# A change to a kernel

A Trainium2 kernel in Tile for eight cores. Each change is traced through the code before it is run; then its result is given, and at the end why.

## The inputs

From the reference program:

~~~python
kernel_name = 'mk_adaln_d1_jaxref_r8_8e0eb6'
~~~

The reference program's inputs, by name, type and shape, before any split over the cores:

~~~text
L0_attn_x: bfloat16 [8, 512, 128]
L0_attn_Wq: bfloat16 [128, 128]
L0_attn_bq: bfloat16 [128]
L0_attn_Wk: bfloat16 [128, 128]
L0_attn_bk: bfloat16 [128]
L0_attn_Wv: bfloat16 [128, 128]
L0_attn_bv: bfloat16 [128]
L0_attn_Wo: bfloat16 [128, 128]
L0_attn_bo: bfloat16 [128]
L0_attn_Wpk: bfloat16 [128, 128]
L0_attn_bpk: bfloat16 [128]
L0_attn_Wpq: bfloat16 [128, 128]
L0_attn_bpq: bfloat16 [128]
L0_attn_rel_emb: bfloat16 [128, 128]
L0_ffn_gate_w: bfloat16 [8, 128]
L0_ffn_expert_gate: bfloat16 [8, 352, 128]
L0_ffn_expert_up: bfloat16 [8, 352, 128]
L0_ffn_expert_down: bfloat16 [8, 128, 352]
L0_ffn_shared_gate: bfloat16 [352, 128]
L0_ffn_shared_up: bfloat16 [352, 128]
L0_ffn_shared_down: bfloat16 [128, 352]
L0_c: bfloat16 [8, 128]
L0_wmod: bfloat16 [128, 768]
~~~

## The kernel

This version passes the check below.

~~~python
import math
import numpy as np
import ml_dtypes
import concourse.bass as bass
import concourse.tile as tile
from concourse import mybir
from concourse.kernels.custom_comms.mesh import tile_mesh_allgather_device
BF = mybir.dt.bfloat16
F32 = mybir.dt.float32
AF = mybir.ActivationFunctionType
ALU = mybir.AluOpType
S = 1.0 / math.sqrt(24.0)
EPS = 1e-5
CORES = ("core_a", "core_b", "hbm")
G8 = [list(range(8))]
def input_shard_spec():
    return {"L0_attn_x": (CORES, None, None), "L0_c": (CORES, None)}
def _consts():
    p = np.arange(128)
    c = np.zeros((128, NC16), np.float32)
    c[:, 0:128] = np.eye(128)
    for w_ in range(2):
        z = c[:, 128 + 256 * w_:384 + 256 * w_].reshape(128, 16, 16)
        z[p, p // 8, p % 8] = 1.0
    c[:, 640:656] = (p[:, None] // 8 == np.arange(16)[None, :])
    f = c[:, 656:]
    f[:, 0:16] = (15 - p[:, None] // 8 == np.arange(16)[None, :])
    for j in range(2):
        for v in range(3):
            rows = p % 16 < 8
            if v < 2:
                rows = rows | (p % 16 == 8 + 2 * v) | (p % 16 == 9 + 2 * v)
            f[:, 16 + 3 * j + v] = ((p // 16) % 2 == j) & rows
    f[:, 22] = ((p % 16 == 8) | (p % 16 == 10))
    f[:, 23] = ((p % 16 == 9) | (p % 16 == 11))
    f[:, 24] = -0.5
    f[:, 25] = np.where(p < 32, 1.0, 0.0)
    f[:, 26] = np.where(p < 32, 0.0, 1.0)
    f[:, 32:40] = np.arange(8)[None, :]
    for r in range(128):
        f[32 * (r // 32) + 8, 40 + r] = 1.0
    return c.astype(ml_dtypes.bfloat16)
NC16 = 656 + 168
FAR = [(0, 192, 448, 0, 0), (2, 448, 512, 0, 0), (1, 320, 512, 0, 0), (2, 0, 192, 64, 1), (1, 0, 64, 192, 1), (3, 64, 320, 0, 1)]
BAND = [(0, 448, 512, 0, 0), (2, 192, 448, 0, 2), (0, 0, 192, 64, 2), (3, 320, 512, 0, 2), (1, 64, 320, 0, 2), (3, 0, 64, 192, 1)]
E = 384
def kernel(tc, ins, outs):
    nc = tc.nc
    out = outs[0]
    V, A, PE, GP, SP = nc.vector, nc.scalar, nc.tensor, nc.gpsimd, nc.sync
    c16d = nc.inline_tensor(_consts(), name="c16d")
    with tc.sbuf_pool(name="sb", bufs=1) as sb, tc.sbuf_pool(name="wk", bufs=3) as wk, \
            tc.psum_pool(name="pss", bufs=3) as pss, tc.psum_pool(name="psw", bufs=2) as psw, \
            tc.tile_pool(name="dr", bufs=1, space=bass.MemoryType.DRAM) as drp, tc.manual_schedule():
        def S2():
            return pss.tile([128, 2, 512], F32, tag="s", name="s")
        def W(dt=F32):
            return psw.tile([128, 512], dt, tag="w", name="w")
        def bias(i, n, eng):
            eng.dma_start(out=brow[:, i, :], in_=ins["L0_attn_" + n].rearrange("(o d) -> o d", o=1))
        nat = {n: sb.tile([128, 128], BF, name="nat" + n) for n in ("Wpk", "Wpq", "rel_emb", "Wq", "Wk", "Wv", "Wo")}
        def ldw(n, eng):
            eng.dma_start(out=nat[n][:], in_=ins["L0_attn_" + n][:, :])
        xt = sb.tile([128, 4, 128], BF, name="xt")
        brow = sb.tile([1, 6, 128], BF, name="brow")
        c16 = sb.tile([128, NC16], BF, name="c16")
        ccol = sb.tile([128, 1], BF, name="ccol")
        wmod = sb.tile([128, 768], BF, name="wmod")
        gwn = sb.tile([8, 128], BF, name="gwn")
        SP.dma_start(out=xt[:], in_=ins["L0_attn_x"][0].rearrange("(p t) d -> p t d", t=4))
        A.dma_start(out=c16[:], in_=c16d[:, :])
        ldw("rel_emb", SP)
        A.dma_start(out=ccol[:], in_=ins["L0_c"][:, :].rearrange("o k -> k o"))
        ldw("Wpk", SP)
        A.dma_start(out=wmod[:], in_=ins["L0_wmod"][:, :])
        ldw("Wpq", SP)
        ldw("Wq", SP)
        ldw("Wk", SP)
        ldw("Wv", SP)
        ldw("Wo", SP)
        bias(4, "bv", SP)
        bias(5, "bo", SP)
        SP.dma_start(out=gwn[:], in_=ins["L0_ffn_gate_w"][:, :])
        bias(2, "bpk", GP)
        bias(3, "bpq", GP)
        bias(0, "bq", GP)
        bias(1, "bk", GP)
        ident = c16[:, 0:128]
        ones = sb.tile([1, 512], BF, name="ones")
        wrm = sb.tile([128, 512], BF, name="wrm")
        V.memset(wrm[:], 0.0)
        V.memset(ones[:], 1.0)
        def warm(n):
            pw = W()
            for i in range(n):
                PE.matmul(pw[:], wrm[:, 0:128], wrm[:], start=True, stop=True)
        warm(10)
        cf = sb.tile([128, 40], F32, name="cf")
        V.tensor_copy(cf[:], c16[:, 656:696])
        sm = cf[:, 0:16]
        V.tensor_scalar(cf[:, 25:26], cf[:, 25:26], S, cf[:, 26:27], op0=ALU.mult, op1=ALU.add)
        fmask = cf[:, 16:22]
        mva = sb.tile([128, 4, 2], F32, name="mva")
        mvb = sb.tile([128, 4, 2], F32, name="mvb")
        bst = sb.tile([128, 8, 6], F32, name="bst")
        rsa = sb.tile([128, 4], F32, name="rsa")
        rsb = sb.tile([128, 4], F32, name="rsb")
        def rstd(mv, rs):
            V.tensor_scalar(rs[:], mv[:, :, 1], EPS, None, op0=ALU.add)
            GP.tensor_tensor(rs[:], rs[:], cf[:, 24:25].to_broadcast([128, 4]), op=ALU.pow)
        for t in range(4):
            V.bn_stats(bst[:, t, :], xt[:, t, :])
        for t in range(4):
            V.bn_aggr(mva[:, t, :], bst[:, t, :])
        rstd(mva, rsa)
        th = sb.tile([128, 1], F32, name="th")
        sc = sb.tile([128, 1], F32, name="sc")
        scb = sb.tile([128, 128], BF, name="scb")
        A.activation(th[:], ccol[:], AF.Tanh, scale=0.5)
        V.tensor_scalar(th[:], th[:], 1.0, 0.5, op0=ALU.add, op1=ALU.mult)
        V.tensor_tensor(sc[:], th[:], ccol[:], op=ALU.mult)
        V.tensor_copy(scb[:], sc[:, 0:1].to_broadcast([128, 128]))
        def tr(srcs):
            ps = W(BF)
            for i, s_ in enumerate(srcs):
                PE.transpose(ps[:, i * 128:(i + 1) * 128], s_, ident)
            return ps
        p1 = tr([nat["rel_emb"][:], nat["Wpk"][:], nat["Wpq"][:]])
        wpT = sb.tile([128, 3, 128], BF, name="wpT")
        A.copy(wpT[:], p1[:, 0:384].rearrange("p (a c) -> p a c", a=3))
        relT = wpT[:, 0, :]
        relR = sb.tile([128, 128], BF, name="relR")
        V.tensor_copy(relR[:, 0:1], p1[:, 127:128])
        V.tensor_copy(relR[:, 1:128], p1[:, 0:128][:, 126::-1])
        pm = W()
        for i in range(4):
            PE.matmul(pm[:, i:i + 1], brow[:, i, :], ones[:, 0:1], start=True, stop=True)
        for j, blk in enumerate((0, 1, 3, 4)):
            PE.matmul(pm[:, 4 + j:5 + j], wmod[:, blk * 128:(blk + 1) * 128], scb[:, 0:1], start=True, stop=True)
        warm(1)
        bmf = sb.tile([128, 10], F32, name="bmf")
        bcol = sb.tile([128, 2], BF, name="bcol")
        V.tensor_copy(bmf[:, 0:8], pm[:, 0:8])
        mcol = bmf[:, 4:8]
        ends = sb.tile([128, 4], F32, name="ends")
        ext = sb.tile([128, 2, E], BF, name="ext")
        dre = drp.tile([2, 128 * E], BF, name="dre")
        RT = [sb.tile([128, 16, E], BF, name=f"RT{w_}") for w_ in range(2)]
        RK, RQ = RT
        pt = S2()
        for w_ in range(2):
            PE.matmul(pt[:, w_, 0:128], wpT[:, 1 + w_, :], relT if w_ == 0 else relR[:], start=True, stop=True)
        pgt = [S2(), S2()]
        for b in range(4):
            for w_ in range(2):
                PE.matmul(pgt[b // 2][32 * w_:32 * w_ + 32, b % 2, :], ones[:, 0:32], brow[:, w_, :].unsqueeze(1).to_broadcast([1, 4, 128]),
                          start=True, stop=False, skip_group_check=True)
        V.tensor_scalar(bmf[:, 8:9], bmf[:, 3:4], S, None, op0=ALU.mult)
        for w_ in range(2):
            ps = pt[:, w_, 0:128]
            mul = (1.0, S)[w_]
            bc = bmf[:, 2 + w_:3 + w_]
            V.tensor_scalar(ends[:, 2 * w_:2 * w_ + 2], ps[:, 0:128:127] if w_ == 0 else ps[:, 127::-127], bc, mul, op0=ALU.add, op1=ALU.mult)
            V.tensor_tensor(c16[:, 128 + 256 * w_:384 + 256 * w_].rearrange("p (h e) -> p h e", e=16)[:, :, 9 - w_:12 - w_:2],
                            c16[:, 640:656].unsqueeze(2).to_broadcast([128, 16, 2]),
                            ends[:, 2 * w_:2 * w_ + 2].unsqueeze(1).to_broadcast([128, 16, 2]), op=ALU.mult)
        V.tensor_copy(bcol[:], bmf[:, 0:2])
        V.tensor_scalar(bmf[:, 5:8:2], bmf[:, 5:8:2], 1.0, None, op0=ALU.add)
        Zq, Zk = c16[:, 128:384], c16[:, 384:640]
        pz = W()
        PE.matmul(pz[:, 0:256], nat["Wq"][:], Zq, start=True, stop=True)
        PE.matmul(pz[:, 256:512], nat["Wk"][:], Zk, start=True, stop=True)
        pad = sb.tile([128, 2, 16, 16], BF, name="pad")
        A.copy(pad[:], pz[:].rearrange("p (w h e) -> p w h e", w=2, h=16))
        pcol = W()
        for w_ in range(2):
            for X in range(2):
                PE.matmul(pcol[:, 2 * w_ + X:2 * w_ + X + 1], (Zq, Zk)[w_][:, X * 128:X * 128 + 128], bcol[:, w_:w_ + 1], start=True, stop=True)
        col = sb.tile([128, 4], F32, name="col")
        xn = sb.tile([128, 4, 128], BF, name="xn")
        for t in range(4):
            V.tensor_scalar(xn[:, t, :], xt[:, t, :], mva[:, t, 0:1], rsa[:, t:t + 1], op0=ALU.subtract, op1=ALU.mult)
        ph = tr([xn[:, t, :] for t in range(4)])
        hT = sb.tile([128, 512], BF, name="hT")
        V.tensor_scalar(hT[:].rearrange("c (p t) -> c t p", t=4), ph[:].rearrange("c (t p) -> c t p", t=4),
                        mcol[:, 1:2], mcol[:, 0:1], op0=ALU.mult, op1=ALU.add)
        V.tensor_scalar(col[:, 0:2], pcol[:, 0:2], S, cf[:, 22:23], op0=ALU.mult, op1=ALU.add)
        V.tensor_scalar(col[:, 2:4], pcol[:, 2:4], cf[:, 23:24], None, op0=ALU.add)
        for w_ in range(2):
            ps = pt[:, w_, 0:128]
            lo, hi = (0, 1) if w_ == 0 else (3, 2)
            A.activation(ext[:, w_, 0:128], ends[:, lo:lo + 1].to_broadcast([128, 128]), AF.Copy)
            A.activation(ext[:, w_, 256:384], ends[:, hi:hi + 1].to_broadcast([128, 128]), AF.Copy)
            A.activation(ext[:, w_, 128:256], ps, AF.Identity, scale=(1.0, S)[w_], bias=bmf[:, (2, 8)[w_]:(3, 9)[w_]])
            SP.dma_start(out=dre[w_].rearrange("(d h c) -> h d c", d=8, h=16), in_=ext[:, w_, :])
        gp_ = sb.tile([128, 16, 16, 8], BF, tag="gp", name="gp_")[0:64]
        for b in range(16):
            for w_ in range(2):
                PE.matmul(pgt[b // 8][32 * w_:32 * w_ + 32, b // 4 % 2, b % 4 * 128:b % 4 * 128 + 128], hT[:, b:512:16], pad[:, w_, :, 0:8],
                          start=False, stop=True, skip_group_check=True)
        for b4 in range(4):
            o_ = gp_[:, :, 12 - 4 * b4:16 - 4 * b4, :][:, :, ::-1, :]
            i_ = pgt[b4 // 2][0:64, b4 % 2, :].rearrange("a (b h d) -> a h b d", b=4, h=16)
            if b4 // 2:
                A.activation(o_, i_, AF.Copy, scale=cf[0:64, 25:26])
            else:
                V.tensor_scalar(o_, i_, cf[0:64, 25:26], None, op0=ALU.mult)
        def table_read(w_, X):
            src = dre[w_]
            n = 8 * E if X == 0 else 8 * E - 16
            SP.dma_start(out=RT[w_][:].rearrange("p h x -> p (h x)")[:, X * 8 * E:X * 8 * E + n],
                         in_=bass.AP(src.tensor, src.offset + (1 - w_) + X * 8 * E, [[1, 16], [16 * E, 8], [1, n]]))
        for X in range(2):
            for w_ in range(2):
                table_read(w_, X)
        qx = [sb.tile([128, 512], BF, name=f"q{X}") for X in range(2)]
        kx = [sb.tile([128, 512], BF, name=f"k{X}") for X in range(2)]
        kv = [sb.tile([128, 6, 512], BF, name=f"kv{X}") for X in range(2)]
        pqk = [None, None]
        def proj(X):
            pqk[X] = (W(), W())
            for w_ in range(2):
                PE.matmul(pqk[X][w_][:], pad[:, w_, X * 8:X * 8 + 8, :].rearrange("p h c -> p (h c)"), hT[:], start=True, stop=True)
        proj(0)
        A.activation(qx[0][:], pqk[0][0][:], AF.Identity, scale=S, bias=col[:, 0:1])
        V.tensor_scalar(kx[0][:], pqk[0][1][:], col[:, 2:3], None, op0=ALU.add)
        for jv in (0, 1, 3, 4):
            V.tensor_scalar(kv[0][:, jv, :], kx[0][:], fmask[:, jv:jv + 1], None, op0=ALU.mult)
        MK = sb.tile([128, 48, 256], BF, tag="MK", name="MK")
        vaug = sb.tile([128, 4, 16, 32], BF, name="vaug")
        for z in range(4):
            GP.memset(MK[:, 16 + 4 * z:20 + 4 * z, :].rearrange("p s x -> p (s x)").bitcast(F32), 0.0)
        GP.memset(vaug[:].bitcast(F32), 0.0)
        GP.memset(vaug[:, :, :, 8:9], 1.0)
        P = sb.tile([128, 16, 1024], BF, tag="P", name="P")
        pbt = {}
        def qk(ps, X, i, pieces, last):
            g, j = i // 2, i % 2
            for ip, (kt, q0, q1, col_, v) in enumerate(pieces):
                c0 = (kt % 2) * 256 + col_
                yield lambda ip=ip, kt=kt, q0=q0, q1=q1, c0=c0, v=v: PE.matmul(
                    ps[:, kt // 2, c0:c0 + q1 - q0], kv[X][32 * g:32 * g + 32, 3 * j + v, kt * 128:kt * 128 + 128],
                    qx[X][32 * g:32 * g + 32, q0:q1], start=(ip < 2), stop=last, skip_group_check=True)
        def zipped(*gens):
            for fs in zip(*gens):
                for f in fs:
                    f()
        def exp_far(ps, X, i):
            A.activation(P[:, X * 8 + i, :], ps[:].rearrange("p b x -> p (b x)"), AF.Exp)
        def pos(ps, X, i):
            h = X * 8 + i
            if (X, i // 4) not in pbt:
                pbt[X, i // 4] = wk.tile([128, 4, 1024], BF, tag="pb", name="pb", bufs=2)
            for B in range(2):
                for jj in range(16):
                    kts = [k for k in (2 * B, 2 * B + 1) if 0 <= 8 * k - 4 + jj < 32]
                    a0 = 8 * kts[0] - 4 + jj
                    o_ = ps[:, B, :].rearrange("p (k w) -> p k w", k=2)[:, kts[0] - 2 * B:kts[-1] + 1 - 2 * B, 16 * jj:16 * jj + 16]
                    r_ = MQ[:, :, h * 32 + a0:h * 32 + a0 + 8 * (len(kts) - 1) + 1:8].rearrange("p b k -> p k b")
                    PE.matmul(o_, RK[:, h, 240 - 16 * jj:368 - 16 * jj], r_, start=False, stop=False, skip_group_check=True)
            for kt in range(4):
                w0, w1 = (64 if kt == 0 else 0), (192 if kt == 3 else 256)
                for s in range(2):
                    for c in range(4):
                        x0 = 112 - 32 * c - 16 * s
                        PE.matmul(ps[32 * c:32 * c + 32, kt // 2, (kt % 2) * 256 + w0:(kt % 2) * 256 + w1],
                                  MK[:, 16 * s:16 * s + 32, h * 16 + 4 * kt + c], RQ[:, h, x0 + w0:x0 + w1],
                                  start=False, stop=True, skip_group_check=True)
            A.activation(pbt[X, i // 4][:, i % 4, :], ps[:].rearrange("p b x -> p (b x)"), AF.Exp)
        def far2(X, i, i2):
            pa, pb = S2(), S2()
            zipped(qk(pa, X, i, FAR, True), qk(pb, X, i2, FAR, True))
            exp_far(pa, X, i)
            exp_far(pb, X, i2)
        def band_far(X, i, X2, i2):
            pa, pb = S2(), S2()
            zipped(qk(pa, X, i, BAND, False), qk(pb, X2, i2, FAR, True))
            exp_far(pb, X2, i2)
            pos(pa, X, i)
        def band2(X, i, i2):
            pa, pb = S2(), S2()
            zipped(qk(pa, X, i, BAND, False), qk(pb, X, i2, BAND, False))
            pos(pa, X, i)
            pos(pb, X, i2)
        C = sb.tile([128, 2, 512], BF, name="C")
        MQ = sb.tile([128, 16, 512], BF, tag="MQ", name="MQ")
        for w_ in range(2):
            pc_ = W(BF)
            for h in range(16):
                PE.transpose(pc_[:, h * 32:h * 32 + 32], gp_[32 * w_:32 * w_ + 32, h].rearrange("a b d -> a (b d)"),
                             ident[32 * w_:32 * w_ + 32, 32 * w_:32 * w_ + 32])
            if w_ == 0:
                V.tensor_copy(C[:, 0, :], pc_[:])
            else:
                V.tensor_copy(C[:, 1, :].rearrange("p (s x) -> p x s", s=2), pc_[:].rearrange("p (x s) -> p x s", s=2))
        p2 = tr([nat["Wv"][:]])
        wvT = sb.tile([128, 128], BF, name="wvT")
        V.tensor_copy(wvT[:], p2[:, 0:128])
        far2(0, 0, 2)
        def exp_q(X, b):
            V.tensor_scalar(MQ[:, b, X * 256:X * 256 + 256], C[:, 0, X * 256:X * 256 + 256], sm[:, b:b + 1], None, op0=ALU.mult)
        def exp_k(X, b, eng):
            o_, i_ = MK[:, b:b + 33:32, X * 128:X * 128 + 128], C[:, 1, :].rearrange("p (s x) -> p s x", s=2)[:, :, X * 128:X * 128 + 128]
            if eng is A:
                A.mul(o_, i_, sm[:, b:b + 1])
            else:
                eng.tensor_scalar(o_, i_, sm[:, b:b + 1], None, op0=ALU.mult)
        for b in range(16):
            exp_q(0, b)
        pv_ = W()
        PE.matmul(pv_[:], ones[:, 0:128], brow[:, 4, :].unsqueeze(1).to_broadcast([1, 4, 128]), start=True, stop=False, skip_group_check=True)
        for t in range(4):
            PE.matmul(pv_[:, t * 128:(t + 1) * 128], hT[:, t * 128:(t + 1) * 128], wvT[:], start=False, stop=True, skip_group_check=True)
        for b in range(6):
            exp_k(0, b, A)
        for jv in (2, 5):
            V.tensor_scalar(kv[0][:, jv, :], kx[0][:], fmask[:, jv:jv + 1], None, op0=ALU.mult)
        for b in range(6, 16):
            exp_k(0, b, V)
        V.tensor_copy(vaug[:, :, :, 0:8], pv_[:].rearrange("p (t h d) -> p t h d", t=4, d=8))
        proj(1)
        A.activation(qx[1][:], pqk[1][0][:], AF.Identity, scale=S, bias=col[:, 1:2])
        A.activation(kx[1][:], pqk[1][1][:], AF.Identity, bias=col[:, 3:4])
        for jv in (0, 1, 3, 4):
            V.tensor_scalar(kv[1][:, jv, :], kx[1][:], fmask[:, jv:jv + 1], None, op0=ALU.mult)
        for jv in (2, 5):
            V.tensor_scalar(kv[1][:, jv, :], kx[1][:], fmask[:, jv:jv + 1], None, op0=ALU.mult)
        for b in range(16):
            exp_q(1, b)
        for b in range(16):
            exp_k(1, b, V)
        wgT = sb.tile([128, 9 * 352], BF, name="wgT")
        wuT = sb.tile([128, 9 * 352], BF, name="wuT")
        wdT = sb.tile([128, 3, 9 * 128], BF, name="wdT")
        for dst, en, sn in ((wgT, "expert_gate", "shared_gate"), (wuT, "expert_up", "shared_up")):
            SP.dma_start_transpose(out=dst[:, 0:2816], in_=ins["L0_ffn_" + en].rearrange("e h d -> (e h) d"))
            SP.dma_start_transpose(out=dst[:, 2816:3168], in_=ins["L0_ffn_" + sn][:, :])
        for c, c0 in enumerate((0, 128, 224)):
            SP.dma_start_transpose(out=wdT[:, c, 0:1024], in_=ins["L0_ffn_expert_down"].rearrange("e d h -> (e d) h")[:, c0:c0 + 128])
            SP.dma_start_transpose(out=wdT[:, c, 1024:1152], in_=ins["L0_ffn_shared_down"][:, c0:c0 + 128])
        gab = sb.tile([128, 256], F32, name="gab")
        gsg = sb.tile([128, 256], F32, name="gsg")
        xg = sb.tile([128, 4, 128], F32, name="xg")
        woG = sb.tile([128, 128], BF, name="woG")
        gwT = sb.tile([128, 8], F32, name="gwT")
        idf = sb.tile([128, 128], F32, name="idf")
        def late_setup():
            pg = W()
            PE.matmul(pg[:, 0:128], scb[:], wmod[:, 256:384], start=True, stop=True)
            PE.matmul(pg[:, 128:256], scb[:], wmod[:, 640:768], start=True, stop=True)
            PE.matmul(pg[:, 256:384], ones[:, 0:128], brow[:, 5, :], start=True, stop=True)
            V.tensor_copy(gab[:], pg[:, 0:256])
            V.tensor_scalar(gsg[:], gab[:], 0.0, 2.0, op0=ALU.is_ge, op1=ALU.mult)
            V.tensor_scalar(gsg[:], gsg[:], -1.0, None, op0=ALU.add)
            V.scalar_tensor_tensor(gab[:], gab[:], -1.0, gab[:], op0=ALU.mult, op1=ALU.max)
            V.scalar_tensor_tensor(gab[:], gab[:], 0.25, gsg[:], op0=ALU.max, op1=ALU.mult)
            V.tensor_tensor(gsg[:, 0:128], gab[:, 0:128], pg[:, 256:384], op=ALU.mult)
            GP.tensor_tensor(xg[:], xt[:], gsg[:, 0:128].unsqueeze(1).to_broadcast([128, 4, 128]), op=ALU.add)
            pw_ = tr([nat["Wo"][:]])
            V.tensor_tensor(woG[:], pw_[:, 0:128], gab[:, 0:128], op=ALU.mult)
            GP.tensor_copy(idf[:], ident)
            GP.memset(wdT[0:32, 2, :], 0.0)
            pgw = W(BF)
            PE.transpose(pgw[:, 0:8], gwn[:], ident[0:8, 0:8])
            V.tensor_copy(gwT[:], pgw[:, 0:8])
        ctx = sb.tile([128, 4, 128], BF, name="ctx")
        def pv(X, gq):
            po = W()
            n = 0
            for src, pieces in ((None, FAR), (pbt[X, gq], BAND)):
                for (kt, q0, q1, col_, v) in pieces:
                    for c in range(4):
                        h = X * 8 + gq * 4 + c
                        c0 = kt * 256 + col_
                        PE.matmul(po[32 * c:32 * c + 32, q0:q1], vaug[:, kt, h, :], (P[:, h, c0:c0 + q1 - q0] if src is None else src[:, c, c0:c0 + q1 - q0]),
                                  start=(n == 0), stop=(n == 11), skip_group_check=True)
                    n += 1
            cu = wk.tile([128, 512], BF, tag="cu", name="cu")
            V.tensor_copy(cu[:], po[:])
            return cu
        def pv_fin(X, gq, cu):
            pt_ = tr([cu[:, t * 128:(t + 1) * 128] for t in range(4)])
            ptv = pt_[:].rearrange("p (t c e) -> p t c e", t=4, c=4)
            rc = wk.tile([128, 4, 4], F32, tag="rc", name="rc")
            V.reciprocal(rc[:], ptv[:, :, :, 8])
            h = X * 8 + gq * 4
            V.tensor_tensor(ctx[:, :, h * 8:h * 8 + 32].rearrange("p t (c d) -> p t c d", c=4), ptv[:, :, :, 0:8],
                            rc[:].unsqueeze(3).to_broadcast([128, 4, 4, 8]), op=ALU.mult)
        mates = [(0, 3), (0, 5), (0, 1), (0, 4), (0, 7), (0, 6), (1, 0), (1, 1), (1, 2), (1, 3), (1, 4), (1, 5), (1, 6), (1, 7)]
        cus = {}
        for n, mate in enumerate(mates):
            band_far(n // 8, n % 8, *mate)
            if n == 2:
                late_setup()
            if n in (4, 8, 12):
                cus[n] = pv((n - 4) // 8, (n - 4) // 4 % 2)
            if n in (5, 9, 13):
                pv_fin((n - 5) // 8, (n - 5) // 4 % 2, cus[n - 1])
        band2(1, 6, 7)
        c3_ = pv(1, 1)
        dm = sb.tile([128, 1], BF, name="dm")
        A.activation(dm[:], pbt[1, 1][:, 3, 1023:1024], AF.Silu)
        warm(2)
        pv_fin(1, 1, c3_)
        warm(2)
        pc = tr([ctx[:, t, :] for t in range(4)])
        ctxT = sb.tile([128, 512], BF, name="ctxT")
        V.tensor_copy(ctxT[:], pc[:])
        po = S2()
        x2 = sb.tile([128, 4, 128], F32, name="x2")
        xh = sb.tile([128, 2, 512], F32, tag="gp", name="xh")
        xn2 = xh[:, 0].rearrange("p (t d) -> p t d", t=4)
        for t in range(4):
            PE.matmul(po[:, t // 2, (t % 2) * 128:(t % 2) * 128 + 128], ctxT[:, t:512:4], woG[:], start=True, stop=True)
        warm(6)
        for t in range(4):
            V.tensor_tensor(x2[:, t, :], po[:, t // 2, (t % 2) * 128:(t % 2) * 128 + 128], xg[:, t, :], op=ALU.add)
            V.bn_stats(bst[:, 4 + t, :], x2[:, t, :])
        for t in range(4):
            V.bn_aggr(mvb[:, t, :], bst[:, 4 + t, :])
        rstd(mvb, rsb)
        warm(8)
        for t in range(4):
            V.tensor_scalar(xn2[:, t, :], x2[:, t, :], mvb[:, t, 0:1], rsb[:, t:t + 1], op0=ALU.subtract, op1=ALU.mult)
        ph2 = W()
        for t in range(4):
            PE.transpose(ph2[:, t * 128:(t + 1) * 128], xn2[:, t, :], idf[:])
        h2f = xh[:, 1]
        h2 = sb.tile([128, 512], BF, name="h2")
        A.activation(h2[:], ph2[:], AF.Identity, scale=mcol[:, 3:4], bias=mcol[:, 2:3])
        V.tensor_scalar(h2f, ph2[:], mcol[:, 3:4], mcol[:, 2:3], op0=ALU.mult, op1=ALU.add)
        acc = W()
        chunks = [(e, c, c0) for e in (8, 0, 1, 2, 3, 4, 5, 6, 7) for c, c0 in enumerate((0, 128, 224))]
        FF = sb.tile([128, 8, 2, 512], BF, tag="MQ", name="FF")
        XE = sb.tile([128, 8, 512], BF, tag="MK", name="XE")
        CB = sb.tile([128, 3, 512], BF, name="CB")
        comb = sb.tile([128, 4, 8], BF, name="comb")
        units = [chunks[i:i + 2] for i in range(0, 27, 2)]
        Hs = {}
        def router():
            pl = W()
            for t in range(4):
                PE.matmul(pl[:, t * 8:t * 8 + 8], h2f[:, t * 128:(t + 1) * 128], gwT[:], start=True, stop=True)
            lg = sb.tile([128, 4, 8], F32, name="lg")
            srt = sb.tile([128, 4, 8], F32, name="srt")
            idx = sb.tile([128, 4, 8], mybir.dt.uint32, name="idx")
            fi = sb.tile([128, 4, 2], F32, name="fi")
            wt = sb.tile([128, 4, 2], F32, name="wt")
            df = sb.tile([128, 4], F32, name="df")
            oh = sb.tile([128, 2, 4, 8], F32, name="oh")
            V.tensor_copy(lg[:], pl[:, 0:32].rearrange("p (t e) -> p t e", e=8))
            for t in range(4):
                V.max(srt[:, t, :], lg[:, t, :])
            V.tensor_tensor(df[:], srt[:, :, 1], srt[:, :, 0], op=ALU.subtract)
            A.activation(df[:], df[:], AF.Tanh, scale=0.5)
            for t in range(4):
                V.max_index(idx[:, t, :], srt[:, t, :], lg[:, t, :])
            V.tensor_copy(fi[:], idx[:, :, 0:2])
            for k in range(2):
                V.tensor_tensor(oh[:, k], cf[:, 32:40].unsqueeze(1).to_broadcast([128, 4, 8]), fi[:, :, k:k + 1].to_broadcast([128, 4, 8]), op=ALU.is_equal)
            V.tensor_scalar(wt[:, :, 0], df[:], -0.5, 0.5, op0=ALU.mult, op1=ALU.add)
            V.tensor_scalar(wt[:, :, 1], df[:], 0.5, 0.5, op0=ALU.mult, op1=ALU.add)
            V.scalar_tensor_tensor(df[:], wt[:, :, 0], 1e-20, wt[:, :, 1], op0=ALU.add, op1=ALU.add)
            V.reciprocal(df[:], df[:])
            V.tensor_tensor(wt[:], wt[:], df[:].unsqueeze(2).to_broadcast([128, 4, 2]), op=ALU.mult)
            for k in range(2):
                V.tensor_tensor(oh[:, k], oh[:, k], wt[:, :, k:k + 1].to_broadcast([128, 4, 8]), op=ALU.mult)
            V.tensor_tensor(comb[:], oh[:, 0], oh[:, 1], op=ALU.add)
        def make_xe(e):
            pe_ = W()
            for t in range(4):
                PE.matmul(pe_[:, t * 128:(t + 1) * 128], comb[:, t, e:e + 1].to_broadcast([128, 128]), ident, start=True, stop=True)
            A.copy(CB[:, e % 3, :], pe_[:])
            if e > 0:
                GP.tensor_tensor(XE[:, e, :], h2[:], CB[:, e % 3, :], op=ALU.mult)
        def gate_up(u):
            n = len(units[u])
            pg_, pu_ = S2(), S2()
            for i, (e, c, c0) in enumerate(units[u]):
                PE.matmul(pg_[:, i, :], wgT[:, e * 352 + c0:e * 352 + c0 + 128], h2[:], start=True, stop=True)
            for i, (e, c, c0) in enumerate(units[u]):
                PE.matmul(pu_[:, i, :], wuT[:, e * 352 + c0:e * 352 + c0 + 128], h2[:] if e in (0, 8) else XE[:, e, :], start=True, stop=True)
            ga_ = FF[:, u % 3]
            A.activation(ga_[:, 0:n, :], pg_[:, 0:n, :], AF.Silu)
            Hs[u] = FF[:, 3 + u % 5]
            if u == 0:
                router()
            V.tensor_tensor(Hs[u][:, 0:n, :], ga_[:, 0:n, :], pu_[:, 0:n, :], op=ALU.mult)
        def scale0(u):
            for i, (e, c, c0) in enumerate(units[u]):
                if e == 0:
                    GP.tensor_tensor(Hs[u][:, i, :], Hs[u][:, i, :], CB[:, 0, :], op=ALU.mult)
        nd = [0]
        def down(u):
            for i, (e, c, c0) in enumerate(units[u]):
                for t in range(4):
                    PE.matmul(acc[:, t * 128:(t + 1) * 128], Hs[u][:, i, t * 128:(t + 1) * 128], wdT[:, c, e * 128:(e + 1) * 128],
                              start=(nd[0] == 0), stop=(nd[0] >= 104), skip_group_check=True)
                    nd[0] += 1
        gate_up(0)
        gate_up(1)
        down(0)
        gate_up(2)
        warm(3)
        make_xe(1)
        make_xe(0)
        make_xe(2)
        gate_up(3)
        scale0(1)
        scale0(2)
        make_xe(3)
        gate_up(4)
        down(3)
        gate_up(5)
        down(1)
        make_xe(4)
        down(4)
        gate_up(6)
        down(2)
        down(5)
        make_xe(5)
        for u in range(7, 14):
            gate_up(u)
            if u in (8, 10):
                make_xe(u // 2 + 2)
            down(u - 1)
        down(13)
        res = sb.tile([128, 4, 128], BF, name="res")
        rf = sb.tile([128, 4, 128], F32, name="rf")
        V.tensor_tensor(rf[:], acc[:].rearrange("p (t d) -> p t d", t=4), gab[:, 128:256].unsqueeze(1).to_broadcast([128, 4, 128]), op=ALU.mult)
        V.tensor_tensor(res[:], rf[:], x2[:], op=ALU.add)
        every = sb.tile([128, 8, 512], BF, tag="P", name="every")
        tile_mesh_allgather_device(tc, every[:], res[:].rearrange("p t d -> p (t d)"), "R p f -> S p R f", replica_groups=G8)
        SP.dma_start(out=out.rearrange("b (p t) d -> p b (t d)", t=4), in_=every[:])
~~~

## The check

Each version is built for the chip and then run in the instruction-level simulator with its race detector on. The run must end, and the outputs must be finite and agree with the reference within bounds. A version can fail by a data race, a semaphore race, a deadlock, NaN or inf, wrong values, a read of memory that it has not written, or a refusal by the build. The simulator fills memory that was never written with NaN and refuses most reads of bytes that still belong to an earlier tile. Tile gives a tile its slot at its first write; tiles of one tag take their slots in the order in which the code first writes them, while other ready work may be reordered; a deadlock over slots is found when the kernel is built.

## Change 1, to the kernel above

~~~diff
--- before.py
+++ after.py
@@ -27,15 +27,16 @@
     f[:, 0:16] = (15 - p[:, None] // 8 == np.arange(16)[None, :])
     for j in range(2):
         for v in range(3):
-            rows = p % 16 < 8
+            rows = (p % 16 < 8) | (p % 16 == 12)
             if v < 2:
                 rows = rows | (p % 16 == 8 + 2 * v) | (p % 16 == 9 + 2 * v)
             f[:, 16 + 3 * j + v] = ((p // 16) % 2 == j) & rows
     f[:, 22] = ((p % 16 == 8) | (p % 16 == 10))
-    f[:, 23] = ((p % 16 == 9) | (p % 16 == 11))
+    f[:, 23] = ((p % 16 == 9) | (p % 16 == 11) | (p % 16 == 12))
     f[:, 24] = -0.5
     f[:, 25] = np.where(p < 32, 1.0, 0.0)
     f[:, 26] = np.where(p < 32, 0.0, 1.0)
+    f[:, 27] = 0.5
     f[:, 32:40] = np.arange(8)[None, :]
     for r in range(128):
         f[32 * (r // 32) + 8, 40 + r] = 1.0
@@ -50,10 +51,16 @@
     V, A, PE, GP, SP = nc.vector, nc.scalar, nc.tensor, nc.gpsimd, nc.sync
     c16d = nc.inline_tensor(_consts(), name="c16d")
     with tc.sbuf_pool(name="sb", bufs=1) as sb, tc.sbuf_pool(name="wk", bufs=3) as wk, \
-            tc.psum_pool(name="pss", bufs=3) as pss, tc.psum_pool(name="psw", bufs=2) as psw, \
+            tc.psum_pool(name="pss", bufs=2) as pss, tc.psum_pool(name="psf", bufs=1) as psf, tc.psum_pool(name="psw", bufs=2) as psw, \
             tc.tile_pool(name="dr", bufs=1, space=bass.MemoryType.DRAM) as drp, tc.manual_schedule():
         def S2():
             return pss.tile([128, 2, 512], F32, tag="s", name="s")
+        def F2():
+            return psf.tile([128, 2, 512], F32, tag="f", name="f")
+        rot = [0]
+        def R2():
+            rot[0] += 1
+            return F2() if rot[0] % 3 == 0 else S2()
         def W(dt=F32):
             return psw.tile([128, 512], dt, tag="w", name="w")
         def bias(i, n, eng):
@@ -147,7 +154,7 @@
         dre = drp.tile([2, 128 * E], BF, name="dre")
         RT = [sb.tile([128, 16, E], BF, name=f"RT{w_}") for w_ in range(2)]
         RK, RQ = RT
-        pt = S2()
+        pt = F2()
         for w_ in range(2):
             PE.matmul(pt[:, w_, 0:128], wpT[:, 1 + w_, :], relT if w_ == 0 else relR[:], start=True, stop=True)
         pgt = [S2(), S2()]
@@ -249,8 +256,6 @@
             A.activation(P[:, X * 8 + i, :], ps[:].rearrange("p b x -> p (b x)"), AF.Exp)
         def pos(ps, X, i):
             h = X * 8 + i
-            if (X, i // 4) not in pbt:
-                pbt[X, i // 4] = wk.tile([128, 4, 1024], BF, tag="pb", name="pb", bufs=2)
             for B in range(2):
                 for jj in range(16):
                     kts = [k for k in (2 * B, 2 * B + 1) if 0 <= 8 * k - 4 + jj < 32]
@@ -266,22 +271,28 @@
                         PE.matmul(ps[32 * c:32 * c + 32, kt // 2, (kt % 2) * 256 + w0:(kt % 2) * 256 + w1],
                                   MK[:, 16 * s:16 * s + 32, h * 16 + 4 * kt + c], RQ[:, h, x0 + w0:x0 + w1],
                                   start=False, stop=True, skip_group_check=True)
+        def exp_band(ps, X, i):
+            if (X, i // 4) not in pbt:
+                pbt[X, i // 4] = wk.tile([128, 4, 1024], BF, tag="pb", name="pb", bufs=2)
             A.activation(pbt[X, i // 4][:, i % 4, :], ps[:].rearrange("p b x -> p (b x)"), AF.Exp)
         def far2(X, i, i2):
-            pa, pb = S2(), S2()
+            pa, pb = F2(), S2()
             zipped(qk(pa, X, i, FAR, True), qk(pb, X, i2, FAR, True))
             exp_far(pa, X, i)
             exp_far(pb, X, i2)
         def band_far(X, i, X2, i2):
-            pa, pb = S2(), S2()
+            pb, pa = F2(), S2()
             zipped(qk(pa, X, i, BAND, False), qk(pb, X2, i2, FAR, True))
             exp_far(pb, X2, i2)
             pos(pa, X, i)
+            exp_band(pa, X, i)
         def band2(X, i, i2):
             pa, pb = S2(), S2()
             zipped(qk(pa, X, i, BAND, False), qk(pb, X, i2, BAND, False))
             pos(pa, X, i)
+            exp_band(pa, X, i)
             pos(pb, X, i2)
+            exp_band(pb, X, i2)
         C = sb.tile([128, 2, 512], BF, name="C")
         MQ = sb.tile([128, 16, 512], BF, tag="MQ", name="MQ")
         for w_ in range(2):
@@ -358,13 +369,42 @@
             GP.tensor_tensor(xg[:], xt[:], gsg[:, 0:128].unsqueeze(1).to_broadcast([128, 4, 128]), op=ALU.add)
             pw_ = tr([nat["Wo"][:]])
             V.tensor_tensor(woG[:], pw_[:, 0:128], gab[:, 0:128], op=ALU.mult)
-            GP.tensor_copy(idf[:], ident)
             GP.memset(wdT[0:32, 2, :], 0.0)
             pgw = W(BF)
             PE.transpose(pgw[:, 0:8], gwn[:], ident[0:8, 0:8])
             V.tensor_copy(gwT[:], pgw[:, 0:8])
+        flag = sb.tile([1, 1], mybir.dt.int32, name="flag")
+        sq = sb.tile([128, 16, 16, 8], BF, name="sq")
+        sqe = sb.tile([128, 2, 128], BF, name="sqe")
+        n2 = sb.tile([64, 256], F32, name="n2")
+        n1 = sb.tile([64, 16], F32, name="n1")
+        nm = sb.tile([16, 4], F32, name="nm")
+        bt = sb.tile([16, 4], F32, name="bt")
+        bm = sb.tile([1, 2], F32, name="bm")
+        def bound1():
+            GP.tensor_tensor(sq[0:64], gp_, gp_, op=ALU.mult)
+            V.tensor_tensor(sqe[:], ext[:, :, 128:256], ext[:, :, 128:256], op=ALU.mult)
+        def bound2():
+            V.tensor_reduce(n2[:], sq[0:64].rearrange("a h b d -> a (h b) d"), axis=mybir.AxisListType.X, op=ALU.add)
+            V.tensor_reduce(n1[:], n2[:].rearrange("a (h b) -> a h b", h=16), axis=mybir.AxisListType.X, op=ALU.max)
+        def bound3():
+            pn = W()
+            PE.transpose(pn[0:16, 0:64], n1[:], idf[0:64, 0:64])
+            PE.matmul(pn[0:16, 128:384], c16[:, 640:656], sqe[:].rearrange("p w r -> p (w r)"), start=True, stop=True)
+            V.tensor_reduce(nm[:, 0:2], pn[0:16, 0:64].rearrange("h (w a) -> h w a", w=2), axis=mybir.AxisListType.X, op=ALU.max)
+            V.tensor_reduce(nm[:, 2:4], pn[0:16, 128:384].rearrange("h (w r) -> h w r", w=2), axis=mybir.AxisListType.X, op=ALU.max)
+            V.tensor_tensor(bt[:, 0:2], nm[:, 1:3], nm[:, 0:1].to_broadcast([16, 2]), op=ALU.mult)
+            V.tensor_tensor(bt[:, 2:3], nm[:, 1:2], nm[:, 3:4], op=ALU.mult)
+            V.tensor_scalar(bt[:, 0:3], bt[:, 0:3], 1.02, 1e-12, op0=ALU.mult, op1=ALU.add)
+            GP.tensor_tensor(bt[:, 0:3], bt[:, 0:3], cf[0:16, 27:28].to_broadcast([16, 3]), op=ALU.pow)
+            V.tensor_reduce(bt[:, 3:4], bt[:, 0:3], axis=mybir.AxisListType.X, op=ALU.add)
+        def bound4():
+            pn = W()
+            PE.transpose(pn[0:1, 0:16], bt[:, 3:4], idf[0:16, 0:16])
+            V.tensor_reduce(bm[:, 0:1], pn[0:1, 0:16], axis=mybir.AxisListType.X, op=ALU.max)
+            V.tensor_scalar(flag[:], bm[:, 0:1], 75.0, None, op0=ALU.is_gt)
         ctx = sb.tile([128, 4, 128], BF, name="ctx")
-        def pv(X, gq):
+        def pv(X, gq, cu=None):
             po = W()
             n = 0
             for src, pieces in ((None, FAR), (pbt[X, gq], BAND)):
@@ -375,7 +415,8 @@
                         PE.matmul(po[32 * c:32 * c + 32, q0:q1], vaug[:, kt, h, :], (P[:, h, c0:c0 + q1 - q0] if src is None else src[:, c, c0:c0 + q1 - q0]),
                                   start=(n == 0), stop=(n == 11), skip_group_check=True)
                     n += 1
-            cu = wk.tile([128, 512], BF, tag="cu", name="cu")
+            if cu is None:
+                cu = wk.tile([128, 512], BF, tag="cu", name="cu")
             V.tensor_copy(cu[:], po[:])
             return cu
         def pv_fin(X, gq, cu):
@@ -386,18 +427,70 @@
             h = X * 8 + gq * 4
             V.tensor_tensor(ctx[:, :, h * 8:h * 8 + 32].rearrange("p t (c d) -> p t c d", c=4), ptv[:, :, :, 0:8],
                             rc[:].unsqueeze(3).to_broadcast([128, 4, 4, 8]), op=ALU.mult)
+        def exact_softmax(cu_last):
+            mx = P[:, 0:2, :].rearrange("p a x -> p (a x)").bitcast(F32).rearrange("p (X b i e) -> p X b i e", X=2, b=4, i=8)
+            stage = P[:, 4:8, :].rearrange("p a x -> p (a x)").bitcast(F32).rearrange("p (n b x) -> p n b x", n=2, b=2)
+            V.memset(mx, 0.0)
+            V.memset(mx[:, :, :, :, 12:13], -3.0e38)
+            for X in range(2):
+                for i in range(8):
+                    for k, (pieces, off) in enumerate(((FAR, 1), (BAND, 3))):
+                        ps = S2()
+                        for f in qk(ps, X, i, pieces, k == 0):
+                            f()
+                        if k:
+                            pos(ps, X, i)
+                        V.tensor_copy(stage[:, k], ps[:])
+                        for B in range(2):
+                            pt_ = W()
+                            for n in range(4):
+                                PE.transpose(pt_[:, n * 128:n * 128 + 128], stage[:, k, B, n * 128:n * 128 + 128], idf[:])
+                            tm = wk.tile([128, 4], F32, tag="tm", name="tm", bufs=2)
+                            V.tensor_reduce(tm[:], pt_[:].rearrange("p (n x) -> p n x", n=4), axis=mybir.AxisListType.X, op=ALU.max)
+                            for n in range(4):
+                                b_ = (2 * B + n // 2 + n % 2 + off) % 4
+                                V.tensor_tensor(mx[:, X, b_, i, 12:13], mx[:, X, b_, i, 12:13], tm[:, n:n + 1], op=ALU.max)
+            V.tensor_scalar(mx, mx, -1.0, None, op0=ALU.mult)
+            for X in range(2):
+                pt_ = W()
+                for b_ in range(4):
+                    PE.transpose(pt_[:, b_ * 128:b_ * 128 + 128], mx[:, X, b_].rearrange("p i e -> p (i e)"), idf[:])
+                V.tensor_tensor(qx[X][:, 64:512], qx[X][:, 64:512], pt_[:, 0:448], op=ALU.add)
+                V.tensor_tensor(qx[X][:, 0:64], qx[X][:, 0:64], pt_[:, 448:512], op=ALU.add)
+            pbt.clear()
+            for X in range(2):
+                for gq in range(2):
+                    for j in range(2):
+                        far2(X, 4 * gq + j, 4 * gq + 2 + j)
+                    for j in range(2):
+                        band2(X, 4 * gq + j, 4 * gq + 2 + j)
+                    if (X, gq) == (1, 1):
+                        pv(1, 1, cu_last)
+                    else:
+                        pv_fin(X, gq, pv(X, gq))
         mates = [(0, 3), (0, 5), (0, 1), (0, 4), (0, 7), (0, 6), (1, 0), (1, 1), (1, 2), (1, 3), (1, 4), (1, 5), (1, 6), (1, 7)]
         cus = {}
         for n, mate in enumerate(mates):
             band_far(n // 8, n % 8, *mate)
             if n == 2:
+                GP.tensor_copy(idf[:], ident)
+                bound1()
+            if n == 6:
                 late_setup()
+                bound2()
+            if n == 7:
+                bound3()
+            if n == 10:
+                bound4()
             if n in (4, 8, 12):
                 cus[n] = pv((n - 4) // 8, (n - 4) // 4 % 2)
             if n in (5, 9, 13):
                 pv_fin((n - 5) // 8, (n - 5) // 4 % 2, cus[n - 1])
         band2(1, 6, 7)
         c3_ = pv(1, 1)
+        over = nc.values_load(flag[0:1, 0:1], min_val=0, max_val=1)
+        with tc.If(over == 1):
+            exact_softmax(c3_)
         dm = sb.tile([128, 1], BF, name="dm")
         A.activation(dm[:], pbt[1, 1][:, 3, 1023:1024], AF.Silu)
         warm(2)
@@ -406,7 +499,7 @@
         pc = tr([ctx[:, t, :] for t in range(4)])
         ctxT = sb.tile([128, 512], BF, name="ctxT")
         V.tensor_copy(ctxT[:], pc[:])
-        po = S2()
+        po = F2()
         x2 = sb.tile([128, 4, 128], F32, name="x2")
         xh = sb.tile([128, 2, 512], F32, tag="gp", name="xh")
         xn2 = xh[:, 0].rearrange("p (t d) -> p t d", t=4)
@@ -475,7 +568,7 @@
                 GP.tensor_tensor(XE[:, e, :], h2[:], CB[:, e % 3, :], op=ALU.mult)
         def gate_up(u):
             n = len(units[u])
-            pg_, pu_ = S2(), S2()
+            pg_, pu_ = R2(), R2()
             for i, (e, c, c0) in enumerate(units[u]):
                 PE.matmul(pg_[:, i, :], wgT[:, e * 352 + c0:e * 352 + c0 + 128], h2[:], start=True, stop=True)
             for i, (e, c, c0) in enumerate(units[u]):
~~~

### Trace

1. Hunks in order.
 - `_consts`: row `p % 16 == 12` joins the six masks and column 23; column 27 becomes 0.5.
 - Pools: `pss` drops to 2 buffers; `psf` (tag "f", 1 buffer), `F2` and `R2` are added.
 - `pt` moves to tag "f".
 - `pos` loses its allocation and exp to `exp_band`; `far2`, `band_far` and `band2` are reordered.
 - `idf` copy leaves `late_setup`; `bound1`–`bound4` and their tiles are added.
 - `pv` accepts a `cu`; `exact_softmax` is added, touching P, qx, "pb", "cu", "tm".
 - Loop: `idf` and `bound1` at n = 2, `late_setup` and `bound2` at 6, `bound3` at 7, `bound4` at 10.
 - `values_load`, then `tc.If(over == 1)`.
 - The late `po` takes F2; `gate_up` takes R2.

2. PSUM space. `pss` 2 × 2 banks, `psf` 2 banks, `psw` 2 × 1 bank: 8 banks of 2 KiB. The Trainium skill's PSUM page gives 8 per partition, so it is exactly full and legal.

3. Slots of "s" and "f". `pt` holds "f" until the three `ext` activations; `pgt` holds both "s" slots until the four `gp_` copies. `far2(0, 0, 2)` then needs one of each, and its predecessors' readers precede it. `band_far` n = 0: pb on "f", pa on "s"; `exp_far` frees "f", `exp_band` frees "s". A middle trip repeats this. `band2(1, 6, 7)` takes two "s", whose earlier users end with their exp. In `gate_up`, rot 1, 2 give s, s; 3, 4 give f, s; 5, 6 give s, f. `pg_` is written before `pu_`, in request order. No cycle among these tags.

4. Row 12 in the default path. `pad` column 12 comes from zero columns of Zq and Zk (only e < 8 and 9/11 or 8/10 are filled). So kx row 12 is 0 + `cf[:, 23]` = 1, and qx row 12 is 0 because column 22 is unchanged. The product adds 0 to each score. Column 27 lies within the 40 columns copied to `cf`, and was unused.

5. New operands. `sq[0:64]` squares `gp_`, all 16 b blocks of which are written by the b4 loop; `xh` takes tag "gp" later. `sqe` reads `ext[:, :, 128:256]`, written by the Identity activations. `idf` is written at n = 2, before `bound3`, `bound4` and `ph2`. `pn[0:16, 0:64]` and `pn[0:16, 128:384]` share one bank; the second start clears written-bits and not data, and nothing accumulates there afterwards. Shapes: [64,16] → [16,64]; 16 × 256 from K = 128; `bt[:, 3:4]` → [1,16]. GpSimd touches only SBUF. Two-input vector operations each have at most one PSUM input. Legal.

6. SBUF space. New: sq 4096, sqe 512, n2 1024, the small ones about 200, tm 64, roughly 5.9 KB. A sum of the printed tiles with padding (P 32768, RT 24576, MK 24576, pb 16384, MQ 16384, kv 12288, wgT and wuT 12672 and the rest) comes to about 203,760 bytes against about 212,992 usable. The gap exceeds 5 KiB; whatever the allgather helper adds is not printed.

7. Fallback arithmetic. `mx` is 1024 floats = 2·4·8·16; `stage` is 2048 = 2·2·512. For FAR, B = 0, n = 0: b_ = 1, queries 192–319, matching 64 + 128·1. For n = 3: b_ = 3, covering 448–511 then 0–63, which matches pieces of kt 1. For BAND n = 0: b_ = 3, matching (0, 448, 512) followed by (0, 0, 192, 64). The transposed row is 16·i + 12, the row where kx is 1. The value arithmetic is sound.

8. Does "cu" close a slot cycle inside the If? `c3_` stays live until `pv_fin(1, 1, c3_)` after it. Inside, three more "cu" tiles are written, each read by its own `pv_fin` at once. With three slots and slots drawn from a free pool, two remain and are enough. `pv(1, 1, cu_last)` writes the tile that already exists, so `c3_` is valid whether or not the branch runs.

9. Is "pb" treated with the same care? Before the If, `pbt[1, 1]` is the tile written at n = 13 and in `band2`. While the If body is traced, `pbt.clear()` runs in Python unconditionally, and `exp_band` allocates new tiles for (0,0), (0,1), (1,0), (1,1). The key `(1, 1)` therefore names a tile whose only writes are inside `tc.If(over == 1)`.

10. The reader after the branch: `A.activation(dm[:], pbt[1, 1][:, 3, 1023:1024], AF.Silu)`. That line is unchanged, but its name now refers to the inner tile. With flag 0 the branch is skipped, and nothing at run time writes that tile. Its slot is one of the two "pb" slots, still holding what old (1,0) or old (1,1) left there. This read is of bytes belonging to an earlier tile, which the simulator refuses.

11. Is the branch skipped? `flag` is `bound > 75`, where the bound sums square roots of products of norms: q·k over 8 dimensions scaled by 1/√24, plus two position terms. The input distribution is not printed. The branch is meant as a rescue for large scores, so ordinary inputs most likely leave flag at 0. If flag were 1, `exp_band(pb, 1, 7)` writes index 3 of the tile first and the read is good.

12. Could the read go unnoticed? `dm` has no reader, and the old bytes are finite exponentials, so no output value suffers. Detection rests on ownership tracking alone; how a skipped branch affects it is not shown.

13. Remaining places. `values_load` follows the write of `flag` at n = 10, and Tile orders that dependency. The fallback's scratch in P is read before `far2` rewrites it, on tracked accesses.

14. Weighing. Banks, tags, masks and fallback mapping close. The one open fault is step 10: a tile written only in a conditional body and read outside it. It depends on flag 0 and on the ownership check, both likely. The forecast is a refused read at the `dm` activation; the main alternative is a pass, since the value is discarded.

Verdict before the run: it reads memory that it has not written, or goes out of bounds (chance of passing: 41 in 100).

### Result

The version read memory that it had not written, or went out of bounds.

~~~text
concourse.bass_interp.WorkerFailure: Worker process crashed during simulation: 2 (exit code 1), 3 (exit code 1), 4 (exit code 1), 5 (exit code 1), 6 (exit code 1), 7 (exit code 1), 8 (exit code 1)
Worker 2 raised RuntimeError: Attempt to read data for sbuf tensor pb_5301 (id: 157) accessed memory that's potentially conflicting with
- pb_1699 (line 276, id: 80)
(The other workers' errors are in this exception's `raised`, and on stderr.)
~~~

## Trying a fix

Steps 9 and 10 found this. The reading tile `pb_5301` is the `(1, 1)` tile made while the `tc.If` body is traced; `pb_1699`, allocated at line 276, is an earlier "pb" tile whose bytes the skipped branch leaves in place. The `dm` line must read a tile written on both paths, and `c3_` is one.

~~~diff
--- before.py
+++ after.py
@@ -493,5 +493,5 @@
             exact_softmax(c3_)
         dm = sb.tile([128, 1], BF, name="dm")
-        A.activation(dm[:], pbt[1, 1][:, 3, 1023:1024], AF.Silu)
+        A.activation(dm[:], c3_[:, 511:512], AF.Silu)
         warm(2)
         pv_fin(1, 1, c3_)
~~~

`c3_` is written in full before the branch, rewritten in place if it is taken, and already held until the last `pv_fin`, so the new read adds no slot demand. No printed line after the join then names a "pb" tile. SBUF is unchanged and the build has already passed. What remains is a fault that the crash hid in the later layers or in the outputs, which seems unlikely. Chance of passing: 85 in 100.

The patched version passed the check.

The pass confirms that the read of the inner "pb" tile was the only fault the check met; the patched version was not run on a chip. The patch cures it: `c3_` is written on both paths. The refusal points to a skipped branch, so the pass most likely says nothing about the values that `exact_softmax` computes. Placing the old `dm` line before `tc.If` would, by the code, be another mend; it was not run.

## Why change 1 failed

The rule that decides the case is the check's own: most reads of bytes that still belong to an earlier tile are refused, and this activation's read is one of them. Before the change nothing cleared `pbt`, and `pos` wrote the `(1, 1)` tile unconditionally, so the same `dm` line was safe.

Only the checker objects here. By the printed code `dm` has no reader, so stale bytes there reach no output; no run on a chip is shown.

The trace in hindsight. The forecast was right, by the right cause; steps 9 and 10 decided it.

Step 1 is wrong in "reordered": `far2`, `band_far` and `band2` still issue their matmuls and exponentials in the old order. One tile of `far2` and one of `band_far` moves to `F2`, and the band exponentials move into `exp_band`.

Step 9 is incomplete in "the tile written at n = 13 and in `band2`": the old `(1, 1)` tile is first written at n = 12, where `band_far(1, 4, 1, 6)` gives i // 4 = 1.

Step 11 guessed flag 0, since the inputs are not printed; the refusal fits that. Step 12's doubt about ownership after a skipped branch is settled: the read is refused. Step 6's helper space is not printed, but the run reached simulation. Step 3 is inexact in "the three `ext` activations": only the Identity activation, one for each `w_`, reads `pt`, while the two Copy activations beside it read `ends`; the slot order it concludes is unaffected. No second fault showed once the read was mended.

To carry over. When a change adds a runtime branch whose body rebinds a Python name or dictionary entry to a new tile, check each later use of that name after the join: it points at a tile written only if the branch runs, even where the using line is unchanged.
